# A change to a kernel

A Trainium2 kernel in raw Bass. Each change is traced through the code before it is run; then its result is given, and at the end why.

## The inputs

From the reference program:

~~~python
kernel_name = 'mk_conv_attn_hybrid_d4_conv_nchw256_r4_712b72'
~~~

The reference program's inputs, by name, type and shape:

~~~text
x: float32 [32, 64, 16, 16]
L0_conv_W: float32 [64, 4]
L0_conv_b: float32 [64]
L1_conv_Wq: float32 [64, 64]
L1_conv_bq: float32 [64]
L1_conv_Wkv: float32 [128, 64]
L1_conv_bkv: float32 [128]
L1_conv_Wproj: float32 [64, 64]
L1_conv_bproj: float32 [64]
L1_conv_dwc_w: float32 [8, 1, 5, 5]
L1_conv_dwc_b: float32 [8]
L1_conv_scale_param: float32 [1, 1, 64]
L2_attn_fc_w: float32 [64, 64]
L2_attn_fc_b: float32 [64]
L2_attn_score_w: float32 [64]
L2_ffn_gate_w: float32 [64, 16]
L2_ffn_gate_b: float32 [16]
L2_ffn_w1: float32 [16, 64, 128]
L2_ffn_w2: float32 [16, 64, 128]
L2_ffn_w3: float32 [16, 128, 64]
L3_attn_qkv_w: float32 [64, 1024]
L3_attn_qkv_b: float32 [1024]
L3_attn_lunchbox: float32 [64, 32]
L3_attn_proj_w: float32 [512, 64]
L3_attn_proj_b: float32 [64]
L3_ffn_gate_w: float32 [64, 16]
L3_ffn_gate_b: float32 [16]
L3_ffn_w1: float32 [16, 64, 128]
L3_ffn_w2: float32 [16, 64, 128]
L3_ffn_w3: float32 [16, 128, 64]
~~~

## The kernel

This version passes the check below. Parts that the changes do not touch are left out, as marked.

~~~python
from contextlib import ExitStack
import numpy as np
import concourse.bass as bass
from concourse import mybir
F32 = mybir.dt.float32
F32R = mybir.dt.float32r
ALU = mybir.AluOpType
ACT = mybir.ActivationFunctionType
AX = mybir.AxisListType
B, C, HH, WW = 32, 64, 16, 16
N = HH * WW
P = 128
Q = B // 2
NT = Q * 2 * 2
NH, HD = 8, C // 8
KS = 5
E, HID = 16, 128
H3 = 8
G = 4
QG = Q // G
# ... lines 21 to 24 left out
    def then(ins):
        n[0] += 1
        ins.then_inc(sem, 1)
        eng.wait_ge(sem, n[0])
# ... lines 29 to 38 left out
        def sb(name, shape, dt=F32):
            return st.enter_context(nc.sbuf_tensor(name, shape, dt))
        ps = st.enter_context(nc.psum_tensor("n_ps", [P, 8, BANK], F32))
# ... lines 42 to 60 left out
        small, big_w, x_in = sem("n_small"), sem("n_bigw"), [sem(f"n_x{g}") for g in range(G)]
        pe_ready, mv_ready, gm_ready, var_ready, sd_ready = (
            sem("n_pe"), sem("n_mv"), sem("n_gm"), sem("n_var"), sem("n_sd"))
        scale_in, bias_in, exp_in, exp_out, ln_in, ln_out = (sem("n_" + n) for n in ("sc", "bi", "ei", "eo", "li", "lo"))
        wt_ready, rowk_ps, later, norm_ready = sem("n_wt"), sem("n_rkp"), sem("n_later"), sem("n_nr")
        own_v, own_p, zeroed = sem("n_ownv"), sem("n_ownp"), sem("n_zero")
        sely_in, turned, rowk_sb, band_ps = (sem("n_" + n) for n in ("sy", "tu", "rks", "bp"))
# ... lines 68 to 226 left out
def stage_qkv(nc, sem, A, K, xn, wqkv, brow, rows2, rowk, sely, mask, bp, epsv, T, QKf, V, FM, S):
    with ExitStack() as st:
        def sb(name, shape, dt=F32):
            return st.enter_context(nc.sbuf_tensor(name, shape, dt))
        ps = st.enter_context(nc.psum_tensor("q_ps", [P, 8, BANK], F32))
# ... lines 232 to 244 left out
        def rows(ap):
            return ap.rearrange("p (r c) -> p r c", c=C)
        def of_depth(t, par, d):
            return t[:, :, par, 0:2 * C].rearrange("p q (b c) -> p q b c", c=C)[:, :, :, d * NH:(d + 1) * NH]
        with nc.Block() as block:
# ... lines 250 to 362 left out
            def _(pool):
# ... lines 364 to 370 left out
            def _(dve):
                then = counter(dve, own_v)
                for g in range(G + 3):
# ... lines 374 to 388 left out
                    if 0 <= g - 2 < G:
# ... lines 390 to 392 left out
                        dve.tensor_tensor(n2[:, r], n2[:, r], n6[:, r], ALU.mult).then_inc(f_ready, 1)
                        scale(dve, g - 2, 0)
def stage_attend(nc, sem, A, K, Xc, QKf, V, FM, wproj, mask, bp, X, WR, XD, zeros, zeroed, weights_in):
    with ExitStack() as st:
        def sb(name, shape, dt=F32):
            return st.enter_context(nc.sbuf_tensor(name, shape, dt))
        ps = st.enter_context(nc.psum_tensor("a_ps", [P, 8, BANK], F32))
# ... lines 400 to 408 left out
        nd_mm, y_ready, yf_ready, t_mm, o_ready, pr_mm, pr_ev = (
            sem("a_" + n) for n in ("nm", "yr", "yf", "tm", "or", "pm", "pe"))
        zeros_set = sem("a_zs")
        with nc.Block() as block:
            @block.sync
            def _(sp):
# ... lines 415 to 421 stand in the diff
                def kv(q):
                    if q >= 2:
                        pe.wait_ge(kv_ev, q - 1)
# ... lines 425 to 448 left out
                def turn(q):
                    if q == 0:
                        pe.wait_ge(qt_ev, Q // 2)
                    if q >= 2:
                        pe.wait_ge(o_ready, q - 1)
                    pe.wait_ge(yf_ready, q + 1)
                    for par in range(2):
                        ins = pe.transpose(ps[:, 2 + q % 2, par * P:(par + 1) * P], yf[:, q % 2, par], K["ident"][:])
                    ins.then_inc(t_mm, 1)
# ... lines 458 to 475 left out
            def _(act):
# ... lines 477 to 486 left out
            def _(pool):
# ... lines 488 to 494 left out
            def _(dve):
# ... lines 496 to 524 left out
    def __init__(self, nc, sem, st, tag, X, out, done, room=None, sq=None):
        self.X, self.out, self.done = X, out, done
        self.xm = st.enter_context(nc.sbuf_tensor(tag + "xm", [P, Q, 2, 2 * C], F32))[:] if room is None else room
        self.sq = st.enter_context(nc.sbuf_tensor(tag + "sq", [P, 2, QG * 4 * C], F32))[:] if sq is None else sq
# ... lines 529 to 536 left out
    def rows(self, t, g):
        return self.flat(t, g).rearrange("p (r c) -> p r c", c=C)
# ... lines 539 to 585 left out
    def part_vector(self, dve, then, part, more=lambda g: None):
        groups = (2 * part, 2 * part + 1)
        for step in (self.sum, lambda dve, then, g: self.center(dve, g), self.variance, self.normalize):
            for g in groups:
                step(dve, then, g)
        for g in groups:
            more(g)
# ... lines 593 to 608 left out
        ln, k = ln_of(), NT // G
        return [(ln.rows(ln.xm if xn is None else xn, g), ln.rows(ln.xm, g), ln.r[:, g * k:(g + 1) * k].unsqueeze(2).to_broadcast([P, k, C]))]
    return out
def stage_pool(nc, sem, A, K, X, LW):
    with ExitStack() as st:
        def sb(name, shape, dt=F32):
            return st.enter_context(nc.sbuf_tensor(name, shape, dt))
        ps = st.enter_context(nc.psum_tensor("p_ps", [P, 8, BANK], F32))
        H = sb("p_h", [P, Q, 2, 2 * C])
# ... lines 618 to 633 left out
        normed, ht_mm, ht_ev, w_mm, w_ev, fc_mm, tanh_done, e_mm = (
            sem("p_" + n) for n in ("normed", "htm", "hte", "wm", "we", "fc", "tanh", "em"))
        exp_in, exp_out, a_ready, spread, scanned = (sem("p_" + n) for n in ("xi", "xo", "ar", "sp", "sc"))
        weighed = [sem(f"p_wg{par}") for par in range(2)]
        ln = LayerNorm(nc, sem, st, "p_", X, plain_norm_out(lambda: ln, H), normed)
        def by_batch(t, par):
            return t[:, :, par, :].rearrange("p q (b c) -> p c q b", b=2)
        with nc.Block() as block:
# ... lines 642 to 645 left out
            def add(eng, par):
                eng.wait_ge(scanned, par + 1)
                rows = X[:, :, par, :].rearrange("p q (b c) -> p q b c", b=2)
                eng.tensor_tensor(rows, rows, BH[:, par].rearrange("p (c q b) -> p q b c", q=Q, b=2), ALU.add)
            @block.sync
            def _(sp):
# ... lines 652 to 661 left out
            def _(pool):
# ... lines 663 to 669 left out
            def _(pe):
# ... lines 671 to 692 left out
            def _(act):
# ... lines 694 to 708 left out
            def _(dve):
# ... lines 710 to 713 left out
                for b2 in range(2):
                    rows = slice(b2 * C, b2 * C + C)
# ... lines 716 to 724 left out
                dve.tensor_tensor(dd[:, :, 0, :], m[:, :, 0:B], m[:, :, 1:B + 1], ALU.subtract).then_inc(exp_in, 1)
                dve.tensor_tensor(dd[:, :, 1, :], e[:], m[:, :, 1:B + 1], ALU.subtract).then_inc(exp_in, 1)
                dve.wait_ge(exp_out, 1)
# ... lines 728 to 734 left out
                dve.tensor_tensor(co[:, :, 0, :], co[:, :, 0, :], s[:, :, 0:B], ALU.mult).then_inc(a_ready, 1)
                weigh(dve, 0)
                dve.wait_ge(weighed[0], 1)
                for par in range(2):
                    dve.wait_ge(spread, par + 1)
                    dve.wait_ge(weighed[par], 1)
                    dve.tensor_tensor_scan(BH[:, par], AE[:, par], BH[:, par], 0.0, ALU.mult, ALU.add
                                           ).then_inc(scanned, 1)
                add(dve, 1)
BS = 256
# ... lines 745 to 784 stand in the diff
        self.blk = sb("blk", [P, 4, E])
        self.own = sb("own", [P, NBLK, E])
        self.ownf = sb("ownf", [P, NBLK])
        self.slotf = sb("slotf", [P, TH])
    def blocks_room(self, st, sem, outlives):
        def sb(name, shape, dt=F32):
            return st.enter_context(self.nc.sbuf_tensor(self.L + name, shape, dt))
        def sems(*names):
# ... lines 793 to 861 stand in the diff
                                        bass.IndirectOffsetOnAxis(self.slot[:, part, k, t:t + 1], 0)
# ... lines 863 to 1033 stand in the diff
            then(dve.scalar_tensor_tensor(out=key[:], in0=key[:], scalar=-64.0, in1=iota,
                                          op0=ALU.mult, op1=ALU.add))
            then(dve.tensor_reduce(m[:, 5], key[:], AX.X, ALU.min))
            if k == 1:
                dve.tensor_tensor(m[:, 2], m[:, 1], m[:, 0], ALU.subtract).then_inc(self.exp_in, 1)
# ... lines 1039 to 1042 left out
        dve.tensor_tensor(by_tile(self.tot[:]), one1[:], key[:], ALU.add).then_inc(self.counted, 1)
        dve.wait_ge(self.exp_out, part + 1)
# ... lines 1045 to 1062 left out
        for k, one in ((0, one1), (1, key)):
            then(dve.tensor_tensor(lg[:], one[:], by_tile(self.off[:]), ALU.mult))
            then(dve.tensor_reduce(self.slotf[:], lg[:], AX.X, ALU.add))
            dve.tensor_copy(self.slot[:, part, k], self.slotf[:]).then_inc(self.slotted, 1)
            dve.wait_ge(self.slotted, 2 * part + k + 1)
        wide_b = [P, NBLK, E]
        then(dve.tensor_tensor(self.own[:], blk[:, 1].unsqueeze(1).to_broadcast(wide_b),
# ... lines 1070 to 1121 stand in the diff
    def combine_quarter(self, dve, then, part, j):
        TQ = TH // 4
        dve.wait_ge(self.gathered[part * 4 + j], 16 * 2 * TQ)
        t0 = part * TH + j * TQ
        x = self.X[:].rearrange("p q a (b c) -> p (q a b) c", b=2)[:, t0:t0 + TQ]
        for k in range(2):
            y = self.GY[part][:, k, j * TQ:(j + 1) * TQ]
            share = self.mx[:, part, 4 + k, j * TQ:(j + 1) * TQ].unsqueeze(2).to_broadcast([P, TQ, C])
            then(dve.tensor_tensor(y, y, share, ALU.mult))
            then(dve.tensor_tensor(x, x, y, ALU.add))
def stage_mixture(nc, sem, mix, first, ready, weights_in, outlives=None):
# ... lines 1133 to 1147 stand in the diff
                pool.wait_ge(*ready)
                for part in range(first, PARTS):
                    mix.scatter(pool, part)
                for part in range(PARTS - 1):
                    mix.gather(pool, part)
            @block.tensor
# ... lines 1154 to 1170 stand in the diff
                        mix.combine(dve, then, part)
def load_linear(sp, A, LW, loaded):
    weights = A["L3_attn_qkv_w"].rearrange("c (s a h d) -> s a c h d", s=2, a=2, d=C)
    bias = A["L3_attn_qkv_b"].rearrange("(s a h d) -> s a d h", s=2, a=2, d=C)
    for k in range(2):
        rows = slice(k * C, (k + 1) * C)
        for s in range(2):
            for a in range(2):
                sp.dma_start(LW["wraw"][rows, s, :, a, :], weights[s, a]).then_inc(loaded, 16)
        sp.dma_start(LW["bq"][rows], bias[0, k], allow_slow_non_contiguous=True).then_inc(loaded, 16)
        sp.dma_start(LW["bv"][rows], bias[1, k], allow_slow_non_contiguous=True).then_inc(loaded, 16)
        sp.dma_start(LW["lb"][rows], A["L3_attn_lunchbox"]).then_inc(loaded, 16)
        sp.dma_start(LW["praw"][rows], A["L3_attn_proj_w"].rearrange("(j d) o -> d j o", d=C)).then_inc(loaded, 16)
        sp.dma_start(LW["pbias"][rows], A["L3_attn_proj_b"].rearrange("(o a) -> o a", a=1)).then_inc(loaded, 16)
    sp.wait_ge(loaded, 16 * 18)
def stage_linear(nc, sem, A, K, X, WR, weights_in, LW, mix, mix_next):
    SCALE = 1.0 / 8.0
    BC = 4
    NC3 = B // BC
    KP = NC3 // PARTS
    BP = B // PARTS
    HP = H3 // 2
    with ExitStack() as st:
        def sb(name, shape, dt=F32):
            return st.enter_context(nc.sbuf_tensor("l_" + name, shape, dt))
        ps = st.enter_context(nc.psum_tensor("l_ps", [P, 8, BANK], F32))
        xn = sb("xn", [P, B // PARTS, 2, C])
        xT = sb("xT", [P, B // PARTS, P])
        sx = sb("sx", [P, B])
        pwb = sb("pwb", [P, H3, 2, C])
        twin = sb("twin", [P, C])
        wraw, praw, pbias, bq, bv, lb = (LW[n] for n in ("wraw", "praw", "pbias", "bq", "bv", "lb"))
# ... lines 1203 to 1209 stand in the diff
        v_mm, v_ev, o_mm, o_ev, t_mm, t_ev = (sem("l_" + n) for n in ("vm", "ve", "om", "oe", "tm", "te"))
        def out(g):
            k = NT // G
            pairs = []
            for par in range(2):
# ... lines 1215 to 1217 left out
                pairs.append((dst, src, r.unsqueeze(3).to_broadcast([P, QG, 2, C])))
            return pairs
        ln = LayerNorm(nc, sem, st, "l_", X, out, normed,
                       room=xT[:].rearrange("p b n -> p (b n)").rearrange("p (q a c) -> p q a c", a=2, c=2 * C))
# ... lines 1222 to 1232 stand in the diff
                mix_next.load_gate(sp)
                load_weights(sp, A, "L3_ffn", WR, weights_in)
            @block.gpsimd
            def _(pool):
# ... lines 1237 to 1239 left out
            def _(pe):
                def channel_major(k):
                    pe.wait_ge(normed, k // 2 + 1)
# ... lines 1243 to 1255 left out
                def value(k, h):
# ... lines 1257 to 1261 left out
                    for par in range(2):
                        rows = slice(par * C, (par + 1) * C)
# ... lines 1264 to 1277 left out
                def turn(k, step):
                    b, par = step // 2, step % 2
                    if step == 0:
                        pe.wait_ge(o_ev, 4 * (k + 1))
                        if k >= 2:
                            pe.wait_ge(t_ev, 2 * (k - 1))
                    ins = pe.matmul(ps[:, 6 + k % 2, step * C:(step + 1) * C],
                                    oT[:, k % 2, b, par].rearrange("p a h m -> p (a h m)"), twin[:], start=True, stop=True)
                    if step == 7:
                        ins.then_inc(t_mm, 1)
                def tokens(part):
# ... lines 1289 to 1295 stand in the diff
                    sums(part)
                    for k in range(part * KP - 1, (part + 1) * KP + 1):
                        for step in range(H3):
# ... lines 1299 to 1304 left out
                    if part == 0:
                        pe.wait_ge(v_ev, KP * HP * 2)
                        pe.wait_ge(o_ev, 4 * KP)
                        pe.wait_ge(t_ev, 2 * KP)
# ... lines 1309 to 1311 left out
            def _(act):
                def out_rows(k):
# ... lines 1314 to 1318 left out
                    for a in range(2):
                        rows = slice(a * C, (a + 1) * C)
# ... lines 1321 to 1324 left out
                def tokens(part):
                    ln.part_scalar(act, part)
                    for k in range(part * KP, (part + 1) * KP):
                        act.wait_ge(xt_mm, k + 1)
                        for u in range(2):
                            ins = act.copy(xT[:, 4 * (k % KP) + 2 * u:4 * (k % KP) + 2 * u + 2].rearrange("p b (j m) -> p b j m", j=4),
                                           ps[:, k % 2, 2 * u * P:2 * (u + 1) * P].rearrange("p (b m j) -> p b j m", b=2, j=4))
                        ins.then_inc(xt_ev, 1)
# ... lines 1333 to 1340 left out
            def _(dve):
                then = counter(dve, own_v)
                def prepare():
                    dve.memset(oT[:], 0.0).then_inc(w_ready, 1)
                    then(dve.memset(pwb[:], 0.0))
                    for k in range(2):
                        rows = slice(k * C, (k + 1) * C)
                        dve.tensor_copy(pwb[rows, :, k, :], praw[rows]).then_inc(w_ready, 1)
                    dve.tensor_tensor(twin[:], K["ident"][:, 0:C], K["ident"][:, C:P], ALU.add).then_inc(w_ready, 1)
# ... lines 1350 to 1352 left out
                def gains(part):
                    b = slice(part * BP, (part + 1) * BP)
                    dve.wait_ge(xt_ev, (part + 1) * KP)
                    dve.tensor_reduce(sx[:, b], xT[:], AX.X, ALU.add).then_inc(sx_ready, 1)
# ... lines 1357 to 1360 left out
                def value(k, h):
# ... lines 1362 to 1364 left out
                    for par in range(2):
                        dve.wait_ge(v_mm, 2 * n + par + 1)
                        dve.scalar_tensor_tensor(
# ... lines 1368 to 1370 left out
                            op0=ALU.add, op1=ALU.mult).then_inc(v_ev, 1)
# ... lines 1372 to 1377 left out
                def last_rows():
                    mix.combine(dve, then, PARTS - 1)
                for part in range(PARTS):
                    if part == 0:
# ... lines 1382 to 1388 stand in the diff
                    for k in range(part * KP, (part + 1) * KP):
                        for h in range(HP):
                            value(k, h)
# ... lines 1392 to 1395 left out
def stage_out(nc, sem, K, X, out, mix):
    with ExitStack() as st:
        ps = st.enter_context(nc.psum_tensor("o_ps", [P, 4, BANK], F32))
        Y = st.enter_context(nc.sbuf_tensor("o_y", [P, Q, N], F32))
        mm, ev, stored, added = (sem("o_" + n) for n in ("mm", "ev", "st", "ad"))
        out_v = out.rearrange("(q b) c y w -> (b c) q (y w)", b=2)
        with nc.Block() as block:
            @block.gpsimd
            def _(pool):
                mix.gather(pool, PARTS - 1)
            @block.tensor
            def _(pe):
# ... lines 1408 to 1419 left out
            def _(act):
# ... lines 1421 to 1423 left out
            def _(dve):
# ... lines 1425 to 1428 left out
            def _(sp):
                for k in range(Q // 2):
                    sp.wait_ge(ev, k + 1)
                    sp.dma_start(out_v[:, 2 * k:2 * k + 2, :], Y[:, 2 * k:2 * k + 2, :]).then_inc(stored, 16)
                sp.wait_ge(stored, 16 * (Q // 2))
def build(nc, A, out):
    with ExitStack() as ctx:
        def sb(name, shape, dt=F32):
            return ctx.enter_context(nc.sbuf_tensor(name, shape, dt))
# ... lines 1438 to 1443 left out
            nc.all_engine_barrier()
            used[:] = keep
        X = sb("X", [P, Q, 2, 2 * C])
# ... lines 1447 to 1453 stand in the diff
            def tmp(name, shape, dt=F32):
                return st.enter_context(nc.sbuf_tensor(name, shape, dt))
            Xc = tmp("Xc", [P, Q, N])
# ... lines 1457 to 1461 left out
            with ExitStack() as st2:
                xn = st2.enter_context(nc.sbuf_tensor("xn0", [P, Q, N], F32))
# ... lines 1464 to 1470 left out
                stage_norm(nc, sem, A, K, Xc, xn, wqkv, brow, rows2, wproj, rowk, sely, epsv, T)
                stage_qkv(nc, sem, A, K, xn, wqkv, brow, rows2, rowk, sely, mask, bp, epsv, T, QKf, V, FM,
                          S=X[:].rearrange("p (g q) a c -> p g (q a c)", g=2))
            WR = ctx.enter_context(nc.sbuf_tensor("WR", [P, E, WC], F32, side="right"))
            zeros = ctx.enter_context(nc.sbuf_tensor("zeros", [P, 4 * P], F32, side="right"))
            stage_attend(nc, sem, A, K, Xc, QKf, V, FM, wproj, mask, bp, X, WR, XD, zeros, zeroed, weights_in)
# ... lines 1477 to 1523 left out
def kernel(**inputs):
# ... lines 1525 to 1528 left out
    for name, a in [(n, inputs[n]) for n in _INS] + list(shape_constants().items()):
        a = np.ascontiguousarray(a)
        arrays[f"in_{name}"] = a
        A[name] = nc.dram_tensor(f"in_{name}", a.shape, mybir.dt.from_np(a.dtype), kind="ExternalInput").ap()
# ... lines 1533 to 1536 left out
~~~

## The check

Each version is built for the chip and then run in the instruction-level simulator with its race detector on. The run must end, and the outputs must be finite and agree with the reference within bounds. A version can fail by a data race, a semaphore race, a deadlock, NaN or inf, wrong values, a read of memory that it has not written, or a refusal by the build. The simulator fills memory that was never written with NaN and refuses most reads of bytes that still belong to an earlier tile.

## Change 1, to the kernel above

~~~diff
--- before.py
+++ after.py
@@ -415,7 +415,7 @@
                 load_weights(sp, A, "L2_ffn", WR, weights_in)
                 sp.wait_ge(zeros_set, 1)
                 for part in range(PARTS):
-                    rows = XD[part].rearrange("(p a b) c -> p a (b c)", p=P, b=4)
+                    rows = XD[part].rearrange("(p a b) c -> p a (b c)", p=P, b=8)
                     sp.dma_start(rows, zeros[:].unsqueeze(1).to_broadcast(rows.shape)).then_inc(zeroed, 16)
             @block.tensor
             def _(pe):
@@ -745,40 +745,44 @@
 PARTS = 2
 TH = NT // PARTS
 UNIT = 2
+SB = 4
+BSB = BS // SB
 NU = -(-(2 * TH * P // BS + E - 1) // UNIT)
 NBLK = NU * UNIT
 WC = 2 * HID + C
+I32 = mybir.dt.int32
 class Mixture:
     def __init__(self, nc, sem, kept, A, K, X, L, WR, XD, YD, GY_last):
         def sb(name, shape, dt=F32):
             return kept.enter_context(nc.sbuf_tensor(L + name, shape, dt))
         self.nc, self.A, self.K, self.X, self.L, self.WR, self.XD, self.YD = nc, A, K, X, L, WR, XD, YD
         self.mx = sb("mx", [P, PARTS, 6, TH])
-        self.slot = sb("slot", [P, PARTS, 2, TH], mybir.dt.int32)
-        self.owner = sb("owner", [P, PARTS, NU, UNIT], mybir.dt.int32)
-        self.gw, self.gb, self.gwr = sb("gw", [P, E]), sb("gb", [P, E]), sb("gwr", [P, 2, E], F32R)
-        self.HL = [None] * PARTS
+        self.slot = sb("slot", [P, PARTS, 2, TH], I32)
+        self.owner = sb("owner", [P, PARTS, NBLK], I32)
+        self.gw, self.gb = sb("gw", [P, E]), sb("gb", [P, E])
+        self.XN = [None] * PARTS
         self.GY = [None] * (PARTS - 1) + [GY_last]
         def sems(*names):
             return [sem(L + n) for n in names]
-        self.g_loaded, self.gw_split, self.normed = sems("gl", "gs", "nm")
-        self.hi, self.lo, self.tr_mm, self.tr_ev, self.lg_mm, self.exp_in, self.exp_out = sems(
-            "hi", "lo", "tm", "te", "lm", "xi", "xo")
+        self.g_loaded, self.normed = sems("gl", "nm")
+        self.tr_mm, self.tr_ev, self.lg_mm, self.lg_out, self.exp_in, self.exp_out = sems("tm", "te", "lm", "lv", "xi", "xo")
         self.counted, self.ranked, self.owned, self.slotted = sems("cn", "rk", "ow", "sl")
         self.scattered = sems(*(f"sc{h}" for h in range(PARTS)))
         self.gathered = sems(*(f"ga{j}" for j in range(PARTS * 4)))
         self.ln = LayerNorm(nc, sem, kept, L, X, plain_norm_out(lambda: self.ln, None), self.normed, room=0, sq=0)
-    def routing_room(self, st, tag, parts, ps, xm=None, sq=None, **lent):
+    def tiles_room(self, st, tag, parts):
+        self.ln.xm = st.enter_context(self.nc.sbuf_tensor(self.L + tag + "xm", [P, len(parts) * Q // PARTS, 2, 2 * C], F32))[:]
+        for part in parts:
+            tiles = self.ln.xm.rearrange("p q a (b c) -> p (q a b) c", b=2)
+            self.XN[part] = tiles[:, part % len(parts) * TH:(part % len(parts) + 1) * TH]
+    def routing_room(self, st, tag, ps, sq=None, **lent):
         def sb(name, shape, dt=F32):
             if name in lent:
                 return lent[name]
             return st.enter_context(self.nc.sbuf_tensor(self.L + tag + name, shape, dt))
         self.ps = ps
-        self.ln.xm = sb("xm", [P, Q // PARTS, 2, 2 * C])[:] if xm is None else xm
         self.ln.sq = sb("sq", [P, 2, QG * 4 * C])[:] if sq is None else sq
-        for part in parts:
-            self.HL[part] = sb(f"hl{part}", [P, TH, 2, C])
-        self.XS = sb("xs", [P, 4, 4 * P], F32R)
+        self.XT = sb("xt", [P, 4, 4 * P])
         self.lg, self.key, self.one1 = sb("lg", [P, TH, E]), sb("key", [P, TH, E]), sb("one1", [P, TH, E])
         self.tot, self.cum, self.off = sb("tot", [P, E, TH], F32R), sb("cum", [P, E, TH]), sb("off", [P, E, TH])
         self.nbk = sb("nbk", [P, E, TH * P // BS])
@@ -793,69 +797,56 @@
             return [sem(self.L + n) for n in names]
         self.GY = [(outlives or st).enter_context(self.nc.sbuf_tensor(f"{self.L}gy{h}", [P, 2, TH, C], F32))
                    for h in range(PARTS - 1)] + self.GY[-1:]
-        self.xb = sb("xb", [P, 4, 4, P])
-        self.xt = sb("xt", [P, 2, UNIT * BS], F32R)
-        self.wb = sb("wb", [P, 4, UNIT, WC])
-        self.wr = sb("wr", [P, 4, 2, UNIT, WC], F32R)
-        self.gate = sb("gate", [P, 2, UNIT * BS])
-        self.hid = sb("hid", [P, 2, UNIT * BS])
-        self.hh = sb("hh", [P, 2, UNIT * BS], F32R)
-        self.hlo = sb("hlo", [P, 2, UNIT * BS], F32R)
-        self.yb = sb("yb", [P, 4, 4 * C])
+        self.xb = sb("xb", [P, 4, SB * C])
+        self.xc = sb("xc", [P, 2, 2, P])
+        self.wr = sb("wr", [P, 3, UNIT, 2 * HID])
+        self.gate = sb("gate", [P, 2, 2, BS])
+        self.hid = sb("hid", [P, 2, UNIT, 2, P])
+        self.yb = sb("yb", [P, 4, SB * C])
         self.own_v, = sems("ov")
-        self.x_in, self.w_in, self.stored = (sems(*(f"{n}{j}" for j in range(4))) for n in ("xl", "wl", "ys"))
-        self.turned, self.xt_out, self.up1, self.up2, self.down = sems("bt", "bx", "b1", "b2", "bd")
-        self.w_hi, self.w_lo, self.silu, self.prod, self.h_hi, self.h_lo, self.y_out = sems(
-            "wh", "wo", "si", "pr", "hh_", "ho", "yo")
-    def free(self, eng, sem, part, n, depth):
-        if isinstance(n, int) and n < depth:
-            if part:
-                eng.wait_ge(sem, part * NU)
-        else:
-            eng.wait_ge(sem, part * NU + n - depth + 1)
-    def steps(self, eng, body):
-        for n in range(8):
-            body(n, n % 4, n // 4)
-        last = (NU - 3) // 4
-        with eng.Fori(2, last) as i:
-            for j in range(4):
-                body(i * 4 + j, j, i)
-        for n in range(4 * last, NU):
-            body(n, n % 4, n // 4)
-    def filled(self, part, j, i):
-        return 16 * (part * ((NU + 3 - j % 4) // 4) + i + j // 4 + 1)
-    def unit_rows(self, t, n):
-        rows = t.rearrange("(n b p s) c -> n p b (s c)", b=UNIT, p=P, s=BS // P)
-        return rows[bass.ds(n, 1)].rearrange("n p b c -> p (n b) c")
+        self.x_in, self.stored = (sems(*(f"{n}{j}" for j in range(4))) for n in ("xl", "ys"))
+        self.w_act, self.w_dve = sems("wa", "wv")
+        self.turned, self.xc_out, self.up, self.silu, self.prod, self.down, self.y_out = sems(
+            "bt", "bx", "bu", "si", "pr", "bd", "yo")
     def load_gate(self, sp):
         for k in range(2):
             sp.dma_start(self.gw[k * C:(k + 1) * C, :], self.A[self.L + "_gate_w"]).then_inc(self.g_loaded, 16)
         sp.dma_start(self.gb[:], self.A[self.L + "_gate_b"].rearrange("(a c) -> a c", a=1).to_broadcast([P, E])
                      ).then_inc(self.g_loaded, 16)
     def sync(self, sp):
+        def load(n):
+            part = n // NU
+            if n % NU == 0:
+                sp.wait_ge(self.scattered[part], 16 * 2 * TH)
+            if n >= 4:
+                sp.wait_ge(self.turned, n - 3)
+            rows = self.XD[part].rearrange("(n p s) c -> n p (s c)", p=P, s=SB)
+            sp.dma_start(self.xb[:, n % 4], rows[n % NU]).then_inc(self.x_in[n % 4], 16)
+        def store(n):
+            sp.wait_ge(self.y_out, n + 1)
+            rows = self.YD[n // NU].rearrange("(n b p s h) c -> n s p b (h c)", b=UNIT, p=BSB, s=2, h=2)
+            for s in range(2):
+                sp.dma_start(rows[n % NU, s], self.yb[s * BSB:(s + 1) * BSB, n % 4].rearrange("p (b x) -> p b x", b=UNIT)
+                             ).then_inc(self.stored[n % 4], 16)
         for part in range(PARTS):
-            def fetch(n, j, i):
-                self.free(sp, self.w_lo, part, n, 4)
-                owners = self.owner[0:1, part, bass.ds(n, 1)].rearrange("p n b -> p (n b)")
-                _, experts = self.nc.values_load_multi_w_load_instructions(
-                    owners, engines=[mybir.EngineType.SP], min_val=0, max_val=E - 1)
-                for b in range(UNIT):
-                    sp.dma_start(self.wb[:, j, b:b + 1], self.WR[:, bass.ds(experts[b], 1)]).then_inc(self.w_in[j], 16)
-            sp.wait_ge(self.owned, part + 1)
-            self.steps(sp, fetch)
+            for n in range(NU + 4):
+                if n < NU:
+                    load(part * NU + n)
+                if n >= 4:
+                    store(part * NU + n - 4)
         for j in range(4):
-            sp.wait_ge(self.stored[j], 16 * PARTS * ((NU + 3 - j) // 4))
+            sp.wait_ge(self.stored[j], 32 * ((PARTS * NU + 3 - j) // 4))
     def scatter(self, pool, part):
         for k in range(2):
             pool.wait_ge(self.slotted, 2 * part + k + 1)
             for t in range(TH):
                 pool.indirect_dma_start(self.XD[part], bass.IndirectOffsetOnAxis(self.slot[:, part, k, t:t + 1], 0),
-                                        self.HL[part][:, t].rearrange("p a c -> p (a c)"), None
+                                        self.XN[part][:, t], None
                                         ).then_inc(self.scattered[part], 16)
     def gather(self, pool, part):
         if part < PARTS - 1:
             for j in range(4):
-                pool.wait_ge(self.stored[j], 16 * (part + 1) * ((NU + 3 - j) // 4))
+                pool.wait_ge(self.stored[j], 32 * (((part + 1) * NU + 3 - j) // 4))
         for t in range(TH):
             for k in range(2):
                 pool.indirect_dma_start(self.GY[part][:, k, t], None, self.YD[part],
@@ -863,171 +854,138 @@
                                         ).then_inc(self.gathered[part * 4 + t // (TH // 4)], 16)
     def route_tensor(self, pe, part, between=lambda: None):
         ps, K = self.ps, self.K
-        TG, KG = NT // G, NT // G // 4
-        for g in (2 * part, 2 * part + 1):
-            pe.wait_ge(self.lo, g + 1)
-            for k in range(g * KG, (g + 1) * KG):
-                if k >= 2:
-                    pe.wait_ge(self.tr_ev, k - 1)
-                for u in range(4):
-                    ins = pe.transpose(ps[:, k % 2, u * P:(u + 1) * P],
-                                       self.HL[part][:, (4 * k + u) % TH].rearrange("p a c -> p (a c)"), K["ident"][:])
-                ins.then_inc(self.tr_mm, 1)
-            pe.wait_ge(self.gw_split, 2)
-            for t in range(g * TG, (g + 1) * TG):
-                pe.wait_ge(self.tr_ev, t // 4 + 1)
-                ins = pe.matmul(ps[:, 2 + t // TG, t % TG * 2 * E:(t % TG + 1) * 2 * E],
-                                self.XS[:, t // 4 % 4, t % 4 * P:(t % 4 + 1) * P],
-                                self.gwr[:].rearrange("p a e -> p (a e)"), start=True, stop=True)
-                if t % 4 == 3:
-                    ins.then_inc(self.lg_mm, 1)
+        for k in range(4 * part, 4 * part + 4):
+            pe.wait_ge(self.normed, k // 2 + 1)
+            if k >= 2:
+                pe.wait_ge(self.tr_ev, k - 1)
+            for u in range(4):
+                i = 8 * (k % 4) + 2 * u
+                ins = pe.transpose(ps[:, k % 2, u * P:(u + 1) * P],
+                                   self.XN[part][:, i:i + 2].rearrange("p t c -> p (t c)"), K["ident"][:])
+            ins.then_inc(self.tr_mm, 1)
+        pe.wait_ge(self.g_loaded, 48)
+        if part:
+            pe.wait_ge(self.lg_out, part)
+        for i in range(TH):
+            pe.wait_ge(self.tr_ev, 4 * part + i // 8 + 1)
+            half = slice(i % 2 * C, (i % 2 + 1) * C)
+            ins = pe.matmul(ps[:, 2 + i % 2, i // 2 * E:(i // 2 + 1) * E],
+                            self.XT[half, i // 8, i // 2 % 4 * P:(i // 2 % 4 + 1) * P], self.gw[half], start=True, stop=True)
+        ins.then_inc(self.lg_mm, 1)
         between()
         pe.wait_ge(self.counted, part + 1)
         m = self.tot[:].rearrange("p e t -> p (e t)")
         pe.matmul(ps[:, 6, :], K["upper"][:], m, start=True, stop=True)
         pe.matmul(ps[:, 7, :], K["ones"][:], m, start=True, stop=True).then_inc(self.ranked, 1)
         pe.wait_ge(self.slotted, 2 * part + 2)
+    def experts(self, eng, engine, n, b0, b1):
+        if n % NU == 0:
+            eng.wait_ge(self.owned, n // NU + 1)
+        owners = self.owner[0:1, n // NU, n % NU * UNIT + b0:n % NU * UNIT + b1]
+        _, found = self.nc.values_load_multi_w_load_instructions(owners, engines=[engine], min_val=0, max_val=E - 1)
+        return found
+    def stage(self, eng, engine, copy, n, b0, b1, done):
+        found = self.experts(eng, engine, n, b0, b1)
+        if n >= 3:
+            eng.wait_ge(self.up, n - 2)
+        for b in range(b0, b1):
+            ins = copy(self.wr[:, n % 3, b], self.WR[:, bass.ds(found[b - b0], 1), 0:2 * HID].rearrange("p a w -> p (a w)"))
+        ins.then_inc(done, 1)
     def tensor(self, pe):
         ps, K = self.ps, self.K
+        def turn(n):
+            if n >= 2:
+                pe.wait_ge(self.xc_out, n - 1)
+            pe.wait_ge(self.x_in[n % 4], 16 * (n // 4 + 1))
+            for s in range(2):
+                ins = pe.transpose(ps[:, n % 2, s * P:(s + 1) * P], self.xb[:, n % 4, s * P:(s + 1) * P], K["ident"][:])
+            ins.then_inc(self.turned, 1)
+        def up(n):
+            pe.wait_ge(self.xc_out, n + 1)
+            pe.wait_ge(self.w_act, n + 1)
+            pe.wait_ge(self.w_dve, n + 1)
+            if n >= 2:
+                pe.wait_ge(self.prod, n - 1)
+            for b in range(UNIT):
+                for w in range(2):
+                    for half in range(2):
+                        rows = slice(half * C, (half + 1) * C)
+                        ins = pe.matmul(ps[:, 2 + n % 2 * 2 + half, w * BS + b * P:w * BS + (b + 1) * P],
+                                        self.wr[rows, n % 3, b, w * HID:(w + 1) * HID],
+                                        self.xc[rows, n % 2, :, b * BSB:(b + 1) * BSB], start=True, stop=True)
+            ins.then_inc(self.up, 1)
+        def down(n, found):
+            if n >= 2:
+                pe.wait_ge(self.y_out, n - 1)
+            pe.wait_ge(self.prod, n + 1)
+            for b in range(UNIT):
+                for half in range(2):
+                    c0 = (2 * b + half) * C
+                    ins = pe.matmul(ps[:, 6 + n % 2, c0:c0 + C], self.hid[:, n % 2, b, half],
+                                    self.WR[:, bass.ds(found[b], 1), 2 * HID:WC], start=True, stop=True)
+            ins.then_inc(self.down, 1)
+        found = {}
         for part in range(PARTS):
-            def turn(n, j, i):
-                self.free(pe, self.xt_out, part, n, 2)
-                pe.wait_ge(self.x_in[j % 4], self.filled(part, j, i))
-                for s in range(4):
-                    ins = pe.transpose(ps[:, j % 2, s * P:(s + 1) * P], self.xb[:, j % 4, s], K["ident"][:])
-                ins.then_inc(self.turned, 1)
-            def up(n, j):
-                count = part * NU + n + 1
-                pe.wait_ge(self.xt_out, count)
-                pe.wait_ge(self.w_lo, count)
-                self.free(pe, self.silu, part, n, 2)
-                x = self.xt[:, j % 2]
-                for bank, c0, done in ((2, 0, self.up1), (4, HID, self.up2)):
-                    if bank == 4:
-                        self.free(pe, self.prod, part, n, 2)
-                    for b in range(UNIT):
-                        slots = slice(b * BS, (b + 1) * BS)
-                        for k in range(2):
-                            ins = pe.matmul(ps[:, bank + j % 2, slots], self.wr[:, j % 4, k, b, c0:c0 + HID], x[:, slots],
-                                            start=(k == 0), stop=(k == 1))
-                    ins.then_inc(done, 1)
-            def down(n, j):
-                self.free(pe, self.y_out, part, n, 2)
-                pe.wait_ge(self.h_lo, part * NU + n + 1)
-                for s in range(4):
-                    o = ps[:, 6 + j % 2, s * P:(s + 1) * P].rearrange("p (a c) -> p a c", a=2)
-                    for k, h in enumerate((self.hh, self.hlo)):
-                        ins = pe.matmul(o, h[:, j % 2, s * P:(s + 1) * P], self.wr[:, j % 4, :, s * P // BS, 2 * HID:WC],
-                                        start=(k == 0), stop=(k == 1))
-                ins.then_inc(self.down, 1)
-            def step(n, j, i):
-                if not isinstance(n, int) or n + 3 < NU:
-                    turn(n + 3, j + 3, i)
-                if not isinstance(n, int) or n + 2 < NU:
-                    up(n + 2, j + 2)
-                down(n, j)
-            for n in range(3):
-                turn(n, n, 0)
-            for n in range(2):
-                up(n, n)
-            self.steps(pe, step)
+            first, last = part * NU, (part + 1) * NU
+            for n in range(first - 2, last):
+                if n + 2 < last:
+                    found[n + 2] = self.experts(pe, mybir.EngineType.PE, n + 2, 0, UNIT)
+                    turn(n + 2)
+                if first <= n + 1 < last:
+                    up(n + 1)
+                if n >= first:
+                    down(n, found.pop(n))
     def route_scalar(self, act, part, between=lambda: None):
         ln, ps = self.ln, self.ps
-        KG = NT // G // 4
-        groups = (2 * part, 2 * part + 1)
         ln.part_scalar(act, part)
-        for g in groups:
-            act.wait_ge(self.normed, g + 1)
-            act.copy(self.HL[part][:, g % 2 * 4 * KG:(g % 2 + 1) * 4 * KG, 0, :].bitcast(F32R), ln.rows(ln.xm, g)
-                     ).then_inc(self.hi, 1)
-        for k in range(2 * part * KG, 2 * (part + 1) * KG):
+        for k in range(4 * part, 4 * part + 4):
             act.wait_ge(self.tr_mm, k + 1)
-            if k >= 4:
-                act.wait_ge(self.lg_mm, k - 3)
-            act.copy(self.XS[:, k % 4], ps[:, k % 2, :]).then_inc(self.tr_ev, 1)
+            if part:
+                act.wait_ge(self.lg_mm, part)
+            act.copy(self.XT[:, k % 4], ps[:, k % 2, :]).then_inc(self.tr_ev, 1)
         between()
         act.wait_ge(self.exp_in, part + 1)
         act.activation(self.mx[:, part, 3], self.mx[:, part, 2], ACT.Exp).then_inc(self.exp_out, 1)
     def scalar(self, act):
         ps = self.ps
+        def tokens(n):
+            act.wait_ge(self.turned, n + 1)
+            if n >= 2:
+                act.wait_ge(self.up, n - 1)
+            act.copy(self.xc[:, n % 2].rearrange("p s n -> p (s n)"), ps[:, n % 2, 0:2 * P]).then_inc(self.xc_out, 1)
+        def silu(n):
+            act.wait_ge(self.up, n + 1)
+            if n >= 2:
+                act.wait_ge(self.prod, n - 1)
+            bank = 2 + n % 2 * 2
+            act.activation(self.gate[:, n % 2], ps[:, bank:bank + 2, 0:BS], ACT.Silu).then_inc(self.silu, 1)
         for part in range(PARTS):
-            def weights(n, j, i):
-                act.wait_ge(self.w_in[j % 4], UNIT * self.filled(part, j, i))
-                self.free(act, self.down, part, n, 4)
-                act.copy(self.wr[:, j % 4, 0], self.wb[:, j % 4]).then_inc(self.w_hi, 1)
-            def load(n, j):
-                self.free(act, self.turned, part, n, 4)
-                act.dma_start(self.xb[:, j % 4].rearrange("p (b s) c -> p b (s c)", b=UNIT),
-                              self.unit_rows(self.XD[part], n)).then_inc(self.x_in[j % 4], 16)
-            def tokens(n, j):
-                act.wait_ge(self.turned, part * NU + n + 1)
-                self.free(act, self.up2, part, n, 2)
-                act.copy(self.xt[:, j % 2], ps[:, j % 2, :]).then_inc(self.xt_out, 1)
-            def silu(n, j):
-                act.wait_ge(self.up1, part * NU + n + 1)
-                self.free(act, self.prod, part, n, 2)
-                act.activation(self.gate[:, j % 2], ps[:, 2 + j % 2, :], ACT.Silu).then_inc(self.silu, 1)
-            def halve(n, j):
-                act.wait_ge(self.prod, part * NU + n + 1)
-                self.free(act, self.down, part, n, 2)
-                act.copy(self.hh[:, j % 2], self.hid[:, j % 2]).then_inc(self.h_hi, 1)
-            def store(n, j):
-                act.wait_ge(self.y_out, part * NU + n + 1)
-                act.dma_start(self.unit_rows(self.YD[part], n), self.yb[:, j % 4].rearrange("p (b c) -> p b c", b=UNIT)
-                              ).then_inc(self.stored[j % 4], 16)
-            def step(n, j, i):
-                peeled = isinstance(n, int)
-                if not peeled or n + 4 < NU:
-                    load(n + 4, j + 4)
-                if not peeled or n + 3 < NU:
-                    weights(n + 3, j + 3, i)
-                    tokens(n + 3, j + 3)
-                if not peeled or n + 2 < NU:
-                    silu(n + 2, j + 2)
-                if not peeled or n + 1 < NU:
-                    halve(n + 1, j + 1)
-                if not peeled or n >= 1:
-                    store(n - 1, j + 3)
-            act.wait_ge(self.scattered[part], 16 * 2 * TH)
-            for n in range(4):
-                load(n, n)
-            for n in range(3):
-                weights(n, n, 0)
-                tokens(n, n)
-            for n in range(2):
-                silu(n, n)
-            halve(0, 0)
-            self.steps(act, step)
-            store(NU - 1, (NU - 1) % 4)
-    def split_gate(self, dve):
-        dve.wait_ge(self.g_loaded, 48)
-        dve.tensor_copy(self.gwr[:, 0], self.gw[:]).then_inc(self.gw_split, 1)
-        dve.wait_ge(self.gw_split, 1)
-        dve.tensor_tensor(self.gwr[:, 1], self.gw[:], self.gwr[:, 0].bitcast(F32), ALU.subtract
-                          ).then_inc(self.gw_split, 1)
+            first, last = part * NU, (part + 1) * NU
+            for n in range(first - 2, last):
+                if n + 2 < last:
+                    tokens(n + 2)
+                    self.stage(act, mybir.EngineType.Activation, act.copy, n + 2, 0, UNIT // 2, self.w_act)
+                if first <= n + 1 < last:
+                    silu(n + 1)
     def route_vector(self, dve, then, part, between=lambda: None):
         nc, ln, ps, K, mx = self.nc, self.ln, self.ps, self.K, self.mx
         full = [P, TH, E]
         lg, key, one1, blk = self.lg, self.key, self.one1, self.blk
         iota = K["iota"][:, 0:E].unsqueeze(1).to_broadcast(full)
-        TG = NT // G
-        def low(g):
-            dve.wait_ge(self.hi, g + 1)
-            hl = self.HL[part][:, g % 2 * TG:(g % 2 + 1) * TG]
-            dve.tensor_tensor(hl[:, :, 1, :], ln.rows(ln.xm, g), hl[:, :, 0, :], ALU.subtract).then_inc(self.lo, 1)
         def by_tile(t):
             return t.rearrange("p e t -> p t e")
-        ln.part_vector(dve, then, part, low)
+        ln.part_vector(dve, then, part)
         between()
         m = mx[:, part]
         def wide(k):
             return m[:, k].unsqueeze(2).to_broadcast(full)
-        dve.wait_ge(self.lg_mm, (part + 1) * TH // 4)
-        both = ps[:, 2 + 2 * part:4 + 2 * part, :].rearrange("p g (t a e) -> p g t a e", a=2, e=E)
-        by_group = lg[:].rearrange("p (g t) e -> p g t e", g=2)
-        then(dve.tensor_tensor(by_group, both[:, :, :, 0],
-                               self.gb[:].unsqueeze(1).unsqueeze(1).to_broadcast([P, 2, TG, E]), ALU.add))
-        then(dve.tensor_tensor(by_group, by_group, both[:, :, :, 1], ALU.add))
+        if part == 0:
+            dve.wait_ge(self.g_loaded, 48)
+        dve.wait_ge(self.lg_mm, part + 1)
+        both = ps[:, 2:4, 0:TH // 2 * E].rearrange("p a (t e) -> p t a e", e=E)
+        dve.tensor_tensor(lg[:].rearrange("p (t a) e -> p t a e", a=2), both,
+                          self.gb[:].unsqueeze(1).unsqueeze(1).to_broadcast([P, TH // 2, 2, E]), ALU.add).then_inc(self.lg_out, 1)
+        dve.wait_ge(self.lg_out, part + 1)
         for k, one in ((0, one1), (1, key)):
             then(dve.tensor_reduce(m[:, k], lg[:], AX.X, ALU.max))
             then(dve.tensor_tensor(key[:], lg[:], wide(k), ALU.is_equal))
@@ -1070,52 +1028,35 @@
                                K["iota"][:, 0:NBLK].unsqueeze(2).to_broadcast(wide_b), ALU.is_le))
         then(dve.tensor_reduce(self.ownf[:], self.own[:], AX.X, ALU.add))
         then(dve.tensor_scalar(self.ownf[:], self.ownf[:], float(E - 1), None, ALU.min))
-        dve.tensor_copy(self.owner[:, part].rearrange("p n b -> p (n b)"), self.ownf[:]).then_inc(self.owned, 1)
+        dve.tensor_copy(self.owner[:, part], self.ownf[:]).then_inc(self.owned, 1)
     def vector(self, dve, then):
         ps = self.ps
+        def product(n):
+            dve.wait_ge(self.silu, n + 1)
+            if n >= 2:
+                dve.wait_ge(self.down, n - 1)
+            bank = 2 + n % 2 * 2
+            parts = "p h (b c) -> p h b c"
+            dve.tensor_tensor(self.hid[:, n % 2].rearrange("p b h c -> p h b c"), self.gate[:, n % 2].rearrange(parts, c=P),
+                              ps[:, bank:bank + 2, BS:2 * BS].rearrange(parts, c=P), ALU.mult).then_inc(self.prod, 1)
+        def result(n):
+            dve.wait_ge(self.down, n + 1)
+            if n >= 4:
+                dve.wait_ge(self.stored[n % 4], 32 * (n // 4))
+            dve.tensor_copy(self.yb[:, n % 4], ps[:, 6 + n % 2, 0:SB * C]).then_inc(self.y_out, 1)
+        def weights(n):
+            self.stage(dve, mybir.EngineType.DVE, dve.tensor_copy, n, UNIT // 2, UNIT, self.w_dve)
         for part in range(PARTS):
-            def weights(n, j):
-                dve.wait_ge(self.w_hi, part * NU + n + 1)
-                dve.tensor_tensor(self.wr[:, j % 4, 1], self.wb[:, j % 4], self.wr[:, j % 4, 0].bitcast(F32),
-                                  ALU.subtract).then_inc(self.w_lo, 1)
-            def product(n, j):
-                dve.wait_ge(self.silu, part * NU + n + 1)
-                dve.wait_ge(self.up2, part * NU + n + 1)
-                self.free(dve, self.h_lo, part, n, 2)
-                dve.tensor_tensor(self.hid[:, j % 2], self.gate[:, j % 2], ps[:, 4 + j % 2, :], ALU.mult
-                                  ).then_inc(self.prod, 1)
-            def rest(n, j):
-                dve.wait_ge(self.h_hi, part * NU + n + 1)
-                dve.tensor_tensor(self.hlo[:, j % 2], self.hid[:, j % 2], self.hh[:, j % 2].bitcast(F32),
-                                  ALU.subtract).then_inc(self.h_lo, 1)
-            def result(n, j, i):
-                dve.wait_ge(self.down, part * NU + n + 1)
-                if not isinstance(n, int) or n >= 4:
-                    dve.wait_ge(self.stored[j % 4], self.filled(part, j, i) - 16)
-                elif part:
-                    dve.wait_ge(self.stored[j % 4], 16 * ((NU + 3 - j) // 4))
-                y = ps[:, 6 + j % 2, :].rearrange("p (s a c) -> p s c a", s=4, a=2)
-                dve.tensor_reduce(self.yb[:, j % 4].rearrange("p (s c) -> p s c", c=C), y, AX.X, ALU.add
-                                  ).then_inc(self.y_out, 1)
-            def step(n, j, i):
-                peeled = isinstance(n, int)
-                if peeled and n >= 1:
-                    result(n - 1, (j + 3) % 4, (n - 1) // 4)
-                if not peeled:
-                    result(n - 1, (j + 3) % 4, i if j else i - 1)
-                if not peeled or n + 3 < NU:
-                    weights(n + 3, j + 3)
-                if not peeled or n + 2 < NU:
-                    product(n + 2, j + 2)
-                if not peeled or n + 1 < NU:
-                    rest(n + 1, j + 1)
-            for n in range(3):
-                weights(n, n)
-            for n in range(2):
-                product(n, n)
-            rest(0, 0)
-            self.steps(dve, step)
-            result(NU - 1, (NU - 1) % 4, (NU - 1) // 4)
+            first, last = part * NU, (part + 1) * NU
+            for n in range(first, first + 2):
+                weights(n)
+            product(first)
+            for n in range(first, last):
+                if n + 2 < last:
+                    weights(n + 2)
+                if n + 1 < last:
+                    product(n + 1)
+                result(n)
     def combine(self, dve, then, part):
         for j in range(4):
             self.combine_quarter(dve, then, part, j)
@@ -1133,15 +1074,13 @@
     with ExitStack() as st:
         ps = st.enter_context(nc.psum_tensor(mix.L + "ps", [P, 8, BANK], F32))
         mix.blocks_room(st, sem, outlives)
-        mix.routing_room(st, "m", range(first, PARTS), ps[:], xm=mix.GY[0][:, 0].rearrange("p t c -> p (t c)").rearrange(
-            "p (q a c) -> p q a c", a=2, c=2 * C),
-            own=mix.GY[0][:, 1].rearrange("p t c -> p (t c)")[:, 0:NBLK * E].rearrange("p (n e) -> p n e", e=E))
+        mix.tiles_room(st, "m", range(first, PARTS))
+        mix.routing_room(st, "m", ps[:])
         with nc.Block() as block:
             @block.sync
             def _(sp):
                 if not first:
                     mix.load_gate(sp)
-                sp.wait_ge(*weights_in)
                 mix.sync(sp)
             @block.gpsimd
             def _(pool):
@@ -1154,17 +1093,20 @@
             def _(pe):
                 for part in range(first, PARTS):
                     mix.route_tensor(pe, part)
+                pe.wait_ge(*weights_in)
                 mix.tensor(pe)
             @block.scalar
             def _(act):
                 for part in range(first, PARTS):
                     mix.route_scalar(act, part)
+                act.wait_ge(*weights_in)
                 mix.scalar(act)
             @block.vector
             def _(dve):
                 then = counter(dve, mix.own_v)
                 for part in range(first, PARTS):
-                    mix.route_vector(dve, then, part, (lambda: None) if part else (lambda: mix.split_gate(dve)))
+                    mix.route_vector(dve, then, part)
+                dve.wait_ge(*weights_in)
                 mix.vector(dve, then)
                 if outlives is None:
                     for part in range(PARTS - 1):
@@ -1203,7 +1145,6 @@
         ls = sb("ls", [P, 1])
         gain = sb("gain", [P, HP, B])
         vg = sb("vg", [P, 2, 2, HP, BC * P])
-        rxs = sb("rxs", [P, 5, BC * P], F32R)
         oT = sb("oT", [P, 2, BC, 2, 2, HP, 16])
         own_v, normed, w_ready = (sem("l_" + n) for n in ("ov", "nm", "wr"))
         xt_mm, xt_ev, g_mm, sx_ready = (sem("l_" + n) for n in ("xm", "xe", "gm", "sx"))
@@ -1222,11 +1163,10 @@
         def lend(t, a, b):
             return t[:, a * TH * E:(a + 1) * TH * E].rearrange("p (x y) -> p x y", x=b)
         vgf = vg[:].rearrange("p k a h n -> p (k a h n)")
-        mix_next.routing_room(st, "l", range(1), ps[:], sq=ln.sq, xs=rxs[:, 0:4],
+        mix_next.tiles_room(st, "l", range(1))
+        mix_next.routing_room(st, "l", ps[:], sq=ln.sq,
                               **{name: lend(vgf, k, TH) for k, name in enumerate(("lg", "key", "one1"))},
-                              **{name: lend(vgf, k + 3, E) for k, name in enumerate(("cum", "off"))},
-                              tot=rxs[:, 4].rearrange("p (e t) -> p e t", e=E),
-                              xm=xn[:].rearrange("p b a c -> p (b a c)").rearrange("p (q a c) -> p q a c", a=2, c=2 * C))
+                              **{name: lend(vgf, k + 3, E) for k, name in enumerate(("cum", "off"))})
         with nc.Block() as block:
             @block.sync
             def _(sp):
@@ -1289,7 +1229,7 @@
                     for k in range(part * KP, (part + 1) * KP):
                         channel_major(k)
                 def next_tokens():
-                    pe.wait_ge(mix_next.tr_ev, 2 * KP)
+                    pe.wait_ge(mix_next.tr_ev, 4)
                     tokens(1)
                 tokens(0)
                 for part in range(PARTS):
@@ -1382,7 +1322,6 @@
                         ln.part_vector(dve, then, 0)
                         prepare()
                     else:
-                        mix_next.split_gate(dve)
                         mix_next.route_vector(dve, then, 0, last_rows)
                         ln.part_vector(dve, then, 1)
                     gains(part)
@@ -1447,7 +1386,7 @@
         K = {"ident": sb("ident", [P, P]), "iota": sb("iota", [P, NBLK]),
              "fill": sb("fill", [P, TH * P // BS]), "reset": sb("reset", [P, E * TH]),
              "upper": sb("upper", [P, P], F32R), "ones": sb("ones", [P, P], F32R)}
-        XD = [nc.dram_tensor(f"blocks_x{h}", (NBLK * BS, P), F32, kind="Internal").ap() for h in range(PARTS)]
+        XD = [nc.dram_tensor(f"blocks_x{h}", (NBLK * BS, C), F32, kind="Internal").ap() for h in range(PARTS)]
         YD = [nc.dram_tensor(f"blocks_y{h}", (NBLK * BS, C), F32, kind="Internal").ap() for h in range(PARTS)]
         zeroed, weights_in = nc.alloc_semaphore(name="zeroed"), nc.alloc_semaphore(name="weights_in")
         with ExitStack() as st:
~~~

### Trace

1. Hunks in order.
- Zero fill of `XD`: `b=4` becomes `b=8`.
- New `SB=4`, `BSB=64`. `owner` is [P, PARTS, NBLK]. `gwr`, `HL` and `gw_split/hi/lo` go, and `lg_out` arrives. `tiles_room` allocates `ln.xm` and `XN`. `XT` (F32) replaces `XS`.
- `blocks_room`: new `xb, xc, wr, gate, hid, yb` and new semaphores. `sync` now loads `xb` and stores `yb`. The scatter reads `XN`.
- `route_tensor`, `experts`, `stage`, `tensor`, `route_scalar`, `scalar`, `route_vector`, `vector`: banks 0/1 hold transposes, banks 2-5 gate and up, banks 6/7 down.
- `stage_mixture`: the `weights_in` wait moves from SP to PE, ACT and DVE.
- `stage_linear`: `rxs` and the lent `xm`, `tot`, `xs` go. The `tr_ev` wait becomes 4.
- `XD` rows are C wide.

2. Constants. NT=64, TH=32, NU=ceil((32+15)/2)=24, NBLK=48, WC=320, KP=4.

3. Zero fill. `XD` is [12288, 64]. With p=128 and b=8, a=12 and rows are [128, 12, 512]. `zeros` is [P, 512], so the shapes match and every row is covered.

4. `tiles_room` size. For two parts, xm is [P, 16, 2, 128], which is 64 tiles, and `XN[part]` takes tiles `part*32` onward. For one part it is [P, 8, 2, 128], 32 tiles, and `part % 1` is 0. The old xm always held 8 q, half of Q, so `ln.flat(t, g)` reached groups 2 and 3 in a half-size tile by some wrap. With `first=0` xm now holds 16 q. If the wrap follows the tile's shape, part 1 lands in tiles 32-63. If it is a fixed `g % 2`, tiles 32-63 are never written. `flat` is left out. The printed lines show `xm` in both full size (`__init__`) and half size (`room=xT`) under one `flat`, and `X` must be read at full size, which is consistent with a shape-driven wrap but does not settle it.

5. Gate matmuls. The transpose k=0, u=1 takes i=2, tiles 2 and 3, giving 128 columns. Output partitions 0-63 are tile 2 and 64-127 are tile 3. Matmul i=3 reads `XT[64:128, 0, 128:256]`, which is correct. For i=31 it reads `XT[64:128, 3, 384:512]` and writes bank 3, columns 240:256. Even i (row tile 0) writes bank 2 and odd i (row tile 64) writes bank 3. The Trainium skill, "PSUM — Partial Sum Buffer", forbids two row tiles in one bank at once, and these banks differ. `both` as `p t a e` gives tile 2t+a, which matches `lg`.

6. Reuse in routing. Part 1 overwrites banks 2/3 after `pe.wait_ge(self.lg_out, part)`. `XT` is overwritten after `act.wait_ge(self.lg_mm, part)`. Banks 0/1 at k≥2 wait `tr_ev` k-1. In `stage_linear`, one part gives four `tr_ev` increments. The old constant `2*KP`=8 counted 4 tiles per step and the new steps carry 8 tiles, so 4 is right. Does `tokens(1)` touch banks 2/3 before DVE reads the logits? Its ACT copy reads `ps[:, k % 2]`, banks 0/1. The body of `channel_major` is left out.

7. Block loads. `load(n)` waits `scattered[part]` ≥ 1024 (64 DMAs × 16) at n%24==0, and `turned` ≥ n-3 frees slot n%4. `turn(n)` waits `x_in[n%4]` ≥ 16(n//4+1): n=0 gives 16, n=25 gives 112 on slot 1 (seventh load), n=47 gives 192. One DMA per slot is in flight, because load n+4 needs turn(n).

8. Layout. The unit row is p*4+s', so block b is partitions 64b to 64b+63. Transpose s puts sub-row 2s+half on partitions half*64, and columns are p. `xc[rows, n%2, :, b*64:(b+1)*64]` is [64, 2, 64], 128 moving columns. The output goes to bank 2+2(n%2)+half, columns w*256+b*128, so each row tile has its own bank. This needs w1 and w2 on both partition halves of `WR`. The old code contracted hi and lo halves over 128 partitions against the same weights, which implies that duplication. `hid[b, half]` columns are (s, p). Down output partitions are s*64+p and columns are (2b+half)*64. The store's row index is `(n b p s h)` = b*256+p*4+2s+h, equal to the load's row. This closes on the rearrange in `store`.

9. PSUM collisions in the block loop. `silu(n)` reads columns 0:256 and `product(n)` reads 256:512 of the same banks. The product waits `silu` ≥ n+1, so they are ordered. `up(n)` waits `prod` ≥ n-1, which covers product(n-2) and through it silu(n-2). For n=0, banks 2/3 were last read for the logits. `route_tensor` ends on `slotted` ≥ 2·part+2, which DVE raises after waiting on `lg_out`. Banks 6/7: `down(n)` waits `y_out` ≥ n-1.

10. SBUF slots. `wr[n%3]` is rewritten after `up` ≥ n-2. `xc` after `up` ≥ n-1, `gate` after `prod` ≥ n-1, `hid` after `down` ≥ n-1. `yb` waits `stored[n%4]` ≥ 32(n//4), two DMAs per unit: n=4 needs 32 and n=47 needs 352. The final wait is 32·12=384, and the gather for part 0 waits 32·6=192. Can stores of part 1 fill that 192? Store 24 needs result(24), which waited for `stored[0]` ≥ 192, so the value 192 is reached only by the first six stores.

11. Deadlock? PE order is turn0, turn1, up0, turn2, up1, down0. ACT order is tokens0, stage0, tokens1, stage1, silu0, tokens2 (up≥1), stage2, silu1. DVE order is w0, w1, product0, w2, product1, result0. Middle trip n=10: DVE w12 needs up≥10, which is up9 and is done. product11 needs silu11 and down≥10. up11 needs w_dve≥12 from trip 9. SP issues load(n) then store(n-4). load5 needs turn1, and store1 needs result1, which needs only loads up to 3 because PE runs turn3, up2, down1. In general down(m) follows turn(m+2), and load(m+2) precedes store(m-2), while result(m) needs store(m-4), issued earlier. At the part edge, SP finishes store23 before load24. Pool scatters all parts before gathering. No cycle appears.

12. Removed waits. SP no longer reads `WR`, and its three readers each wait `weights_in`. `split_gate` carried `g_loaded` 48, now waited by PE and by DVE at part 0. With `first=1` the DVE wait occurred in the earlier stage, before the barrier. `normed` replaces `lo`. With `first=1`, part 0's scatter of `XN[0]` must occur inside `stage_linear`, whose pool lines are left out. The scatter waits `slotted`, which follows the normalise on DVE.

13. Legality and space. Each `experts` call waits `owned` at n%NU==0, once per engine and part. New are register-offset operands on ACT, DVE and the PE moving operand, in float32. The Trainium skill, "SBUF — State Buffer", allows start addresses held in registers. Registers: 48 unrolled loads per engine, two values each on PE, up to three units live. The Trainium skill does not say how many registers exist or when they are freed. The old SP loop peeled 8 + 4 loads of two values. Space: `blocks_room` shrinks strongly. `stage_linear` loses `hl0` (16 KiB) and `rxs` (10 KiB), and gains xm 8 KiB, xt 8 KiB and tot 2 KiB, so it shrinks too. The DVE product has one PSUM input and its patterns have three free dims.

14. Weighing. No printed line shows a race, cycle or layout error. Open points are the build's handling of 96 unrolled register loads on PE with a register-offset matmul operand, and the unseen `flat` for the 16-q xm. The riskiest new access is the rewrite of `wr[:, n % 3]` under the matmuls, closed by `eng.wait_ge(self.up, n - 2)`. The forecast is a pass, with a build refusal as the next most likely outcome.

Verdict before the run: it passes the check (chance of passing: 50 in 100).

### Result

The version passed the check. It also gave the right result on a Trainium2 chip.

## Why change 1 passed

A near version deadlocked:

~~~text
DeadlockException: Deadlock detected!
simulate(): machine quiescent with 9 timeline(s) still parked — deadlock:
  Core 0: PE waits for SP, SP waits for DVE, DVE waits for ACT, ACT waits for PE.
  Core 0: PE is stuck at I-4094 (Matmult, kernel.py:901): L2_ffnxl0 (Sem154) is 96 and must be >= 112. SP I-1867 (DMACopy, kernel.py:824) would add 16, but comes 5 instructions after I-1860, where SP is stuck; 5 more instructions would add to it.
  Core 0: SP is stuck at I-1860 (DMACopy, kernel.py:829): L2_ffnyo (Sem170) is 22 and must be >= 23. DVE I-7472 (TensorCopy, kernel.py:1044) would add 1, but comes 3 instructions after I-7468, where DVE is stuck; 25 more instructions would add to it.
[cut]
~~~

From that version to this one (the hunks that bear on the fault; one other is left out):

~~~diff
--- before.py
+++ after.py
@@ -925,14 +925,15 @@
                                     self.WR[:, bass.ds(found[b], 1), 2 * HID:WC], start=True, stop=True)
             ins.then_inc(self.down, 1)
-        last = PARTS * NU
         found = {}
-        for n in range(-2, last):
-            if n + 2 < last:
-                found[n + 2] = self.experts(pe, mybir.EngineType.PE, n + 2, 0, UNIT)
-                turn(n + 2)
-            if 0 <= n + 1 < last:
-                up(n + 1)
-            if n >= 0:
-                down(n, found.pop(n))
+        for part in range(PARTS):
+            first, last = part * NU, (part + 1) * NU
+            for n in range(first - 2, last):
+                if n + 2 < last:
+                    found[n + 2] = self.experts(pe, mybir.EngineType.PE, n + 2, 0, UNIT)
+                    turn(n + 2)
+                if first <= n + 1 < last:
+                    up(n + 1)
+                if n >= first:
+                    down(n, found.pop(n))
     def route_scalar(self, act, part, between=lambda: None):
         ln, ps = self.ln, self.ps
@@ -959,11 +960,12 @@
             bank = 2 + n % 2 * 2
             act.activation(self.gate[:, n % 2], ps[:, bank:bank + 2, 0:BS], ACT.Silu).then_inc(self.silu, 1)
-        last = PARTS * NU
-        for n in range(-2, last):
-            if n + 2 < last:
-                tokens(n + 2)
-                self.stage(act, mybir.EngineType.Activation, act.copy, n + 2, 0, UNIT // 2, self.w_act)
-            if 0 <= n + 1 < last:
-                silu(n + 1)
+        for part in range(PARTS):
+            first, last = part * NU, (part + 1) * NU
+            for n in range(first - 2, last):
+                if n + 2 < last:
+                    tokens(n + 2)
+                    self.stage(act, mybir.EngineType.Activation, act.copy, n + 2, 0, UNIT // 2, self.w_act)
+                if first <= n + 1 < last:
+                    silu(n + 1)
     def route_vector(self, dve, then, part, between=lambda: None):
         nc, ln, ps, K, mx = self.nc, self.ln, self.ps, self.K, self.mx
~~~

The most fragile place is the edge between the two parts, units 22 to 24 with NU=24. `sync` loops per part over `range(NU + 4)`, so SP issues stores 20 to 23 before load 24. The rule comes from the code: nothing that results 22 and 23 depend on may wait for load 24.

The near version ran its loops to `last = PARTS * NU`. At n=22, PE issued `turn(24)` ahead of `up(23)` and `down(22)`. That turn waits for `x_in[0]` to reach 16·(24//4+1)=112, and six loads gave 96, as the message shows for `L2_ffnxl0`. SP stood at store 22, which needs `y_out` ≥ 23, while `L2_ffnyo` was 22.

The message gives DVE waiting for ACT and ACT waiting for PE. Those are likely `product(23)` waiting for `silu(23)`, which ACT issues after `tokens(24)`, and `tokens(24)` waiting for `turned` ≥ 25.

In this version `first, last = part * NU, (part + 1) * NU` with `if n + 2 < last` keeps `turn(24)` behind `down(23)` and `tokens(24)` behind `silu(23)`. The bound `n + 1 < last` is needed as well: it keeps `up(24)` behind `down(23)` and, in `vector`, `product(24)` behind `result(23)`. Part 0 drains, the stores go out, and load 24 follows. The same SP order stands in both versions, and these bounds protect it. The bound on PE alone would leave ACT blocked at `tokens(24)` (not run).

The trace in hindsight. Step 11 decided it, but it closed the part edge only halfway. "In general down(m) follows turn(m+2), and load(m+2) precedes store(m-2)" is false for m=22 and 23: `down(22)` and `down(23)` precede `turn(24)`, and load 24 follows stores 20 to 23. The step noted SP's order at the edge but not the bound `n + 2 < last` that makes it safe. Step 14 named `wr[:, n % 3]` as the riskiest access and passed over the edge.

Steps 4, 6 and 12 rested on left-out lines, and step 8 inferred the duplicated weights. The result settles `flat` for the 16-q xm, the weight layout, and the register loads with register-offset operands, which built and gave the right result on the chip.

To carry over. When several engines pipeline one stream of units and one queue drains its stores at a part boundary before the next load, run the last two units of the part by hand on every engine. Check that no look-ahead into the next part is issued ahead of work those stores wait for.
